# A change to a kernel

A Trainium2 kernel in raw Bass. Each change is traced through the code before it is run; then its result is given, and at the end why.

## The inputs

From the reference program:

~~~python
kernel_name = 'mk_seq_preln_d1_jaxref_r8_8eafc3'
~~~

The reference program's inputs, by name, type and shape:

~~~text
L0_attn_x: float32 [8, 512, 128]
L0_attn_in_proj_w: float32 [256, 128]
L0_attn_conv_w: float32 [128, 8]
L0_attn_conv_b: float32 [128]
L0_attn_x_proj_w: float32 [40, 128]
L0_attn_dt_proj_w: float32 [128, 8]
L0_attn_dt_proj_b: float32 [128]
L0_attn_A_log: float32 [128, 16]
L0_attn_D_param: float32 [128]
L0_attn_out_proj_w: float32 [128, 128]
L0_attn_ln1_g: float32 [128]
L0_attn_ln1_b: float32 [128]
L0_attn_ln2_g: float32 [128]
L0_attn_ln2_b: float32 [128]
L0_attn_w1: float32 [512, 128]
L0_attn_b1: float32 [512]
L0_attn_w2: float32 [128, 512]
L0_attn_b2: float32 [128]
L0_ffn_router_w: float32 [128, 8]
L0_ffn_w1: float32 [8, 128, 256]
L0_ffn_w2: float32 [8, 256, 128]
~~~

## The kernel

This version passes the check below. Parts that the changes do not touch are left out, as marked.

~~~python
import concourse.bass as bass
from concourse import mybir
from contextlib import ExitStack
FP32 = mybir.dt.float32
FP32R = mybir.dt.float32r
BF16 = mybir.dt.bfloat16
ALU = mybir.AluOpType
ACT = mybir.ActivationFunctionType
AX = mybir.AxisListType
NB, T, D = 8, 512, 128
P = 128
NT = T // P
NS = 16
KC = 8
HF = 4
NE, FE = 8, 2
PAIRS = NE // 2
WARM = 20
EPS_LN, EPS_TOP = 1e-5, 1e-9
EPS_PAIR = EPS_LN * EPS_LN / (1.0 + EPS_LN)
PAIR_GAIN = (1.0 + EPS_LN) ** -0.5
BCP = 96
V_CONVB, V_DTB, V_D, V_G1, V_B1, V_G2, V_B2, V_FB, V_ALOG = 0, 1, 2, 3, 4, 5, 6, 7, 11
NV = V_ALOG + NS
R_H, R_B = 4, 3
UNITS = [(b, 0, T) for b in range(NB - 1)] + [(NB - 1, 0, T // 2), (NB - 1, T // 2, T // 2)]
NU = len(UNITS)
FIRST_ROUND, ROUNDS = -2, NU + 3
LEAD = FIRST_ROUND + 1
def length(b):
    return UNITS[b][2]
def blocks(b):
    return UNITS[b][2] // P
def goes_on(b):
    return b < NU and UNITS[b][1] > 0
NORMS, FRONT, SCAN, MIDDLE, EXPERT, TAIL = range(6)
def stages(i):
    out = []
    for b in (i + 2, i + 1, i, i - 1, i - 2, i - 3):
        if not 0 <= b < NU:
            b = None
        out.append(b)
    return out
def rounds(body):
    for i in range(FIRST_ROUND, ROUNDS):
        body(i)
def mamba_moe(nc, x, vecs, in_wT, conv_rows, xbc_wT, xdt_w, dt_wT, out_wT, w1T, w2T, b2, router_w,
              moe_w1, moe_w2, identity, select, tie_limit, out):
    ctx = ExitStack()
    with ctx:
        def sb(name, shape, dt=FP32):
            return ctx.enter_context(nc.sbuf_tensor(name, shape, dt))
        def sem(name):
            return ctx.enter_context(nc.semaphore(name))
# ... lines 55 to 81 left out
        delta = sb("delta", [P, 2 * T])
        u = sb("u", [P, 2 * T])
        bc = sb("bc", [BCP, 2 * T], BF16)
# ... lines 85 to 108 left out
        x3T = [sb(f"x3T{k}", [P, T], FP32R) for k in range(2)]
# ... lines 110 to 124 left out
        def bank(name):
            return ctx.enter_context(nc.psum_tensor(name, [P, T], FP32))
        pBC = [bank(f"pBC{k}") for k in range(3)]
        pG = [bank("pG0"), bank("pG1")]
# ... lines 129 to 141 left out
        t1_mm, xnfull_done, xnhi_done, xnlo_done, conv_mm, xc_done = (
            sem("t1_mm"), sem("xnfull_done"), sem("xnhi_done"), sem("xnlo_done"), sem("conv_mm"), sem("xc_done"))
        convf_done, zw_split = sem("convf_done"), sem("zw_split")
        halohi_done, halolo_done = sem("halohi_done"), sem("halolo_done")
        z_mm, zs_done, bc_mm, bchi_done = sem("z_mm"), sem("zs_done"), sem("bc_mm"), sem("bchi_done")
        resid_done, midp_done, bc_done = sem("resid_done"), sem("midp_done"), sem("bc_done")
        delta_mm, delta_read, expd_done, lnd_done = sem("delta_mm"), sem("delta_read"), sem("expd_done"), sem("lnd_done")
        onepd_done, limit_done, g_done, glim_done, relu_e_done, delta_done, u_done = (
            sem("onepd_done"), sem("limit_done"), sem("g_done"), sem("glim_done"), sem("relu_e_done"),
            sem("delta_done"), sem("u_done"))
# ... lines 152 to 154 left out
        yg_done, out_mm, x1_done, xb_done, xx_done = sem("yg_done"), sem("out_mm"), sem("x1_done"), sem("xb_done"), sem("xx_done")
        t2_mm, x2T_done, hid_mm, hid_done, ffn_mm, res_done = (
            sem("t2_mm"), sem("x2T_done"), sem("hid_mm"), sem("hid_done"), sem("ffn_mm"), sem("res_done"))
        t3_mm, x3hi_done, x3T_done = sem("t3_mm"), sem("x3hi_done"), sem("x3T_done")
        m1w_split, rw_split = sem("m1w_split"), sem("rw_split")
        router_mm, rlog_done, rexp_done, rchain, cw_done = (
            sem("router_mm"), sem("rlog_done"), sem("rexp_done"), sem("rchain"), sem("cw_done"))
        ehid_mm, silu_done, eout_mm, ym_done, acc_done = (
            sem("ehid_mm"), sem("silu_done"), sem("eout_mm"), sem("ym_done"), sem("acc_done"))
# ... lines 164 to 167 left out
        crows = nc.dram_tensor("crows", (2, NS, T), FP32, kind="Internal").ap()
        def of(t, b):
            at = b % (t.shape[1] // T) * T
            return t[:, at:at + length(b)]
        def xu(b):
            at = UNITS[b][0] * T + UNITS[b][1]
            return xs[:, at:at + length(b)]
        def wide(t, b):
            return t[:, 0:length(b)]
        def weights(b):
            at = b % NB * NT * NE
            return cw[:, at:at + blocks(b) * NE]
        def tok(ap, j):
            return ap[:, j * D:(j + 1) * D]
        def B_bank(b, n):
            return pBC[(b * NS + n) % R_B]
        def state_at(st, m):
            return (st[SCAN], m) if m < NS else (st[FRONT], m - NS)
        def slot_in(st, busy, idle):
            return busy if st[SCAN] is not None else idle
        FRONT_LOADS = 9
        BACK_LOADS = 5
# ... lines 190 to 194 left out
        def _(sp):
            sp.dma_start(xs4[:, 0], xv[:, 0]).then_inc(x0_loaded, 16)
            sp.dma_start(vec[:, :], vecs).then_inc(w_loaded, 16)
            sp.dma_start(ident[:, :], identity).then_inc(w_loaded, 16)
            sp.dma_start(inw[:, :], in_wT).then_inc(w_loaded, 16)
            sp.dma_start(convb, conv_rows.unsqueeze(0).broadcast_to([P, KC, D])).then_inc(w_loaded, 16)
            sp.dma_start(xbcw[:, :], xbc_wT).then_inc(w_loaded, 16)
            sp.dma_start(xdtw[:, :], xdt_w).then_inc(w_loaded, 16)
            sp.dma_start(dtw[:, :], dt_wT).then_inc(w_loaded, 16)
            sp.dma_start(sel[:, :], select).then_inc(w_loaded, 16)
            sp.dma_start(tie[:, :], tie_limit).then_inc(w_loaded, 16)
            sp.dma_start(xs4[:, 1], xv[:, 1]).then_inc(x1_loaded, 16)
            sp.dma_start(rw[:, :], router_w).then_inc(wm_loaded, 16)
            sp.dma_start(m1w, moe_w1).then_inc(wm_loaded, 16)
            sp.dma_start(xs4[:, 2:NB], xv[:, 2:NB]).then_inc(xr_loaded, 16)
            sp.dma_start(outw[:, :], out_wT).then_inc(wb_loaded, 16)
            sp.dma_start(f1w[:, :], w1T).then_inc(wb_loaded, 16)
            sp.dma_start(f2w[:, :, :], w2T).then_inc(wb_loaded, 16)
            sp.dma_start(b2all[:, :], b2.broadcast_to([P, D])).then_inc(wb_loaded, 16)
            sp.dma_start(m2w[:, :, :, :], moe_w2).then_inc(wb_loaded, 16)
            for i in range(-1, ROUNDS):
                b = i + 1
                if b < NU:
                    sp.wait_ge(crow_done, b + 1)
                    if b >= 2:
                        sp.wait_ge(C_loaded[3], 16 * (b - 1))
                    sp.dma_start(crows[b % 2][:, 0:length(b)], crow[NS:2 * NS, 0:length(b)]).then_inc(crow_stored, 16)
                    sp.wait_ge(crow_stored, 16 * (b + 1))
                    for q in range(4):
                        if b >= 1 and q < 2:
                            sp.wait_ge(quad_added[q], 16 * b)
                        elif b >= 1:
                            sp.wait_ge(ysum_done, 2 * (b - 1) + q - 1)
                        sp.dma_start(hC[:, 4 * q:4 * q + 4, 0:length(b)],
                                     crows[b % 2:b % 2 + 1, 4 * q:4 * q + 4, 0:length(b)].broadcast_to([P, 4, length(b)])).then_inc(C_loaded[q], 16)
                b = i - 3
                if 0 <= b < NU:
                    sp.wait_ge(acc_done, (b + 1) * PAIRS)
                    batch, j = UNITS[b][0], UNITS[b][1] // P
                    sp.dma_start(ov[:, batch, j:j + blocks(b)], xs4[:, batch, j:j + blocks(b)]).then_inc(stored, 16)
            sp.wait_ge(stored, 16 * NU)
        HIDDEN_AT = [2, 4, 6, 8, 10, 12, 14, 16]
        SILU_AT = [3, 5, 7, 9, 11, 13, 15, 17]
        OUT_AT = [5, 7, 9, 11, 13, 15, 17, 19]
        ACT_WEIGHS = (0, 2, 4, 6)
        WEIGH_AT = [6, 8, 10, 12, 14, 16, 18, 20]
        CONV_AT = (14, 14, 14, 15, 15, 16, 16, 16)
        CONV_TERMS = ((0, 0), (1, 0), (0, 1))
        FFN_AT = (12, 12, 13, 13)
        BANK = dict(t1=0, conv=0, bc=0, delta=0, z=0, h3=1, t3=1, router=1, out=1, t2=1, h0=1, h1=1, h2=1, ffn=1)
        def z_bank(st):
            return slot_in(st, BANK["z"], 1 - BANK["z"])
        def ln_place(st, b):
            return wide(slot_in(st, pG[BANK["bc"]], lnd), b)
        def experts_at(slots, n, st):
            for e, slot in enumerate(slots):
                if slot < NS and slot == n and st[EXPERT] is not None:
                    yield st[EXPERT], e
                if slot >= NS and slot - NS == n and st[TAIL] is not None:
                    yield st[TAIL], e
        @block.tensor
        def _(pe):
            turns = [("t3", (1,), EXPERT, 1, x3T_done, 1, 1), ("out", (2,), MIDDLE, 1, x1_done, 1, 1),
                     ("delta", (3,), FRONT, 0, delta_read, 1, 1), ("router", (4,), EXPERT, 1, rlog_done, 1, 1),
                     ("z", (5,), FRONT, 0, zs_done, 1, 1), ("t2", (6,), MIDDLE, 1, x2T_done, 1, 1),
                     ("bc", (7,), FRONT, 0, glim_done, 1, 1), ("h0", (7,), MIDDLE, 1, hid_done, HF, 1),
                     ("h1", (8,), MIDDLE, 1, hid_done, HF, 2), ("h2", (9,), MIDDLE, 1, hid_done, HF, 3),
                     ("h3", (10,), MIDDLE, 1, hid_done, HF, 4), ("ffn", FFN_AT, MIDDLE, 1, res_done, 1, 1),
                     ("t1", (12,), NORMS, 0, xnfull_done, 1, 1), ("conv", CONV_AT, NORMS, 0, xc_done, 1, 1)]
            assert [(t[0], t[3]) for t in turns if t[3] != BANK[t[0]]] == []
            def bank_of(st, k):
                return z_bank(st) if turns[k][0] == "z" else turns[k][3]
            def wait_bank(i, k):
                for back in range(1, 2 * len(turns)):
                    j = k - back
                    r = i if j >= 0 else i - 1
                    if r < FIRST_ROUND:
                        return
                    _, _, stage, _, read, per, nth = turns[j % len(turns)]
                    b = stages(r)[stage]
                    if bank_of(stages(r), j % len(turns)) == bank_of(stages(i), k) and b is not None:
                        if read is glim_done and stages(r)[SCAN] is None:
                            read = resid_done
                        pe.wait_ge(read, b * per + nth)
                        return
            def transposes(b, dst, src, done):
                for j in range(blocks(b)):
                    last = nc.tensor.transpose(tok(dst, j), tok(src, j), ident[:, :])
                last.then_inc(done, 1)
            pe.wait_ge(w_loaded, 16 * FRONT_LOADS)
            nc.tensor.matmul(pG[0][:, 0:D], xdtw[:, :], dtw[:, :], start=True, stop=True).then_inc(deltaw_mm, 1)
            pe.wait_ge(deltaw_done, 1)
            def product(st, name, b, part):
                pg = pG[z_bank(st) if name == "z" else BANK[name]]
                if name == "router":
                    pe.wait_ge(x3T_done, b + 1)
                    if b == 0:
                        pe.wait_ge(rw_split, 2)
                    for j in range(blocks(b)):
                        for k, (a, w) in enumerate(((0, 0), (0, 1), (1, 0))):
                            last = nc.tensor.matmul(pg[:, j * NE:(j + 1) * NE], x3T[a][:, j * P:(j + 1) * P],
                                                    rwp[w][:, :], start=(k == 0), stop=(k == 2))
                    last.then_inc(router_mm, 1)
                elif name == "out":
# ... lines 299 to 301 left out
                    last.then_inc(out_mm, 1)
                elif name == "t1":
                    pe.wait_ge(norm_done[1], b + 1)
                    transposes(b, pg, xn1, t1_mm)
# ... lines 306 to 332 left out
                elif name == "delta":
                    pe.wait_ge(xc_done, b + 1)
                    nc.tensor.matmul(wide(pg, b), deltaw[:, :], of(xc, b), start=True, stop=True).then_inc(delta_mm, 1)
                elif name == "ffn":
                    if part >= blocks(b):
                        return
                    if part == 0:
                        pe.wait_ge(hid_done, HF * b + HF)
                    for k in range(HF):
                        last = nc.tensor.matmul(tok(pg, part), hid[:, k, part * P:(part + 1) * P], f2w[:, k, :],
# ... lines 343 to 345 left out
                else:
                    k = int(name[1])
                    if k == 0:
                        pe.wait_ge(x2T_done, b + 1)
                    nc.tensor.matmul(wide(pg, b), f1w[:, k * P:(k + 1) * P], wide(x2T, b), start=True, stop=True).then_inc(hid_mm, 1)
            def broadcast(row, bank, b, done):
                nc.tensor.matmul(wide(bank, b), sel[:, row:row + 1].broadcast_to([BCP, P]), of(bc, b), start=True, stop=True).then_inc(done, 1)
            def broadcast_B(b, n):
                if n == 0:
                    pe.wait_ge(bc_done, 2 * b + 2)
                if b * NS + n >= R_B:
                    pe.wait_ge(scan_done, b * NS + n - R_B + 1)
                broadcast(n, B_bank(b, n), b, B_mm)
            def expert_hidden(b, e):
                if e == 0:
                    pe.wait_ge(x3T_done, b + 1)
                    if b == 0:
                        pe.wait_ge(m1w_split, 2)
                for f in range(FE):
                    if b * NE + e >= 1:
                        pe.wait_ge(silu_done, b * NE * FE + e * FE + f - 1)
                    for k, (w, a) in enumerate(((0, 0), (1, 0), (0, 1))):
                        last = nc.tensor.matmul(wide(pH[f], b), m1wp[w][:, e, f * P:(f + 1) * P], wide(x3T[a], b),
                                                start=(k == 0), stop=(k == 2))
                    last.then_inc(ehid_mm, 1)
            def expert_out(b, e):
                pe.wait_ge(silu_done, b * NE * FE + e * FE + 2)
                if b * NE + e >= 1:
                    pe.wait_ge(ym_done, b * NE + e)
                for j in range(blocks(b)):
                    for f in range(FE):
                        last = nc.tensor.matmul(tok(pO, j), hm[:, (e % 2) * FE + f, j * P:(j + 1) * P], m2w[:, e, f, :],
                                                start=(f == 0), stop=(f == FE - 1))
                last.then_inc(eout_mm, 1)
            def experts(st, n):
                for b, e in experts_at(HIDDEN_AT, n, st):
                    expert_hidden(b, e)
                for b, e in experts_at(OUT_AT, n, st):
                    expert_out(b, e)
            def broadcasts_at(i, n):
                if i == LEAD:
                    return {13: (NS, NS + 1, NS + 2), 15: (NS + 3,)}.get(n, ())
                return () if i == LEAD + 1 and n < 2 else (n + 2,)
# ... lines 389 to 413 left out
        def _(act):
            act.wait_ge(w_loaded, 16 * FRONT_LOADS)
            act.wait_ge(deltaw_mm, 1)
            nc.scalar.activation(deltaw[:, :], pG[0][:, 0:D], ACT.Copy).then_inc(deltaw_done, 1)
            DECAYS_AFTER = {13: (16, 17, 18)}
            def decays_before(i):
                if i == NU - 2:
                    return {3: (10, 11, 12, 13, 14, 15), 14: (19, 20, 21), 15: (22, 23)}
                if i == NU - 1:
                    return {4: (8, 9, 10), 5: (11, 12), 10: (13, 14, 15)}
                if i == LEAD:
                    return {11: (16, 17), 13: (18,), 14: (19, 20, 21, 22, 23), 15: (24, 25)}
                return {3: (10, 11, 12, 13, 14, 15), 14: (19, 20, 21, 22, 23), 15: (24, 25)}
            def decay(b, n):
                if n == 0:
                    act.wait_ge(delta_done, b + 1)
                    if b == 0:
                        act.wait_ge(negA_done, 1)
                if b >= 1:
                    act.wait_ge(scan_done, (b - 1) * NS + n + 1)
                nc.scalar.activation(dA[:, n, 0:length(b)], of(delta, b), ACT.Exp,
                                     scale=negA[:, n:n + 1]).then_inc(dA_done, 1)
            def normalise(k, b, dst, src):
                h, q = (0, k) if k < 2 else (k, 0)
                act.wait_ge(shift_done[h], b + 1)
                for j in range(blocks(b)):
                    last = nc.scalar.activation(tok(dst, j), tok(src, j), ACT.Identity,
                                                scale=rstd[h][:, q, j:j + 1], bias=shift[h][:, q, j:j + 1])
                last.then_inc(norm_done[k], 1)
            def weigh(b, e):
                act.wait_ge(eout_mm, b * NE + e + 1)
                if e == 0:
                    act.wait_ge(cw_done, b + 1)
                if b * NE + e >= 1:
                    act.wait_ge(ym_done, b * NE + e)
                w = weights(b)
                for j in range(blocks(b)):
                    last = nc.scalar.activation(tok(ym[:, 0, :], j), tok(pO, j), ACT.Copy,
                                                scale=w[:, j * NE + e:j * NE + e + 1])
                last.then_inc(ym_done, 1)
            def gate(st, front):
                act.wait_ge(z_mm, front + 1)
                if front >= 2:
                    act.wait_ge(yg_done, front - 1)
                nc.scalar.activation(of(zs, front), wide(pG[z_bank(st)], front), ACT.Silu).then_inc(zs_done, 1)
            def weigh_even(st, n):
                for b, e in experts_at(WEIGH_AT, n, st):
                    if e in ACT_WEIGHS:
                        weigh(b, e)
            def normalise_input(norms):
                if norms >= 1:
                    act.wait_ge(xnhi_done, norms)
                    act.wait_ge(xnlo_done, norms)
                normalise(1, norms, xn1, xu(norms))
            def decays_and_silu(i, st, n):
# ... lines 469 to 473 left out
                for b, e in experts_at(SILU_AT, n, st):
                    for f in range(FE):
                        act.wait_ge(ehid_mm, b * NE * FE + e * FE + f + 1)
                        if b * NE + e >= 2:
                            act.wait_ge(eout_mm, b * NE + e - 1)
                        nc.scalar.activation(hm[:, (e % 2) * FE + f, 0:length(b)], wide(pH[f], b), ACT.Silu).then_inc(silu_done, 1)
                if n == 3:
                    for m in decays_before(i).get(n, ()):
# ... lines 482 to 484 left out
            def body(i):
                st = stages(i)
                norms, front, middle, expert = st[NORMS], st[FRONT], st[MIDDLE], st[EXPERT]
                for n in range(NS):
                    if norms is not None and n == (8 if i == LEAD else 11) and st[SCAN] is None:
# ... lines 490 to 492 left out
                    if norms is not None and n == (15 if i == LEAD else 11):
                        if norms >= 4:
                            act.wait_ge(x1_done, norms - 3)
                        normalise(0, norms, of(xa, norms), xu(norms))
                    if norms is not None and n == 12:
                        act.wait_ge(t1_mm, norms + 1)
                        if norms == 0:
                            act.wait_ge(gain1_done, 1)
                        nc.scalar.activation(wide(xn1, norms), wide(pG[BANK["t1"]], norms), ACT.Identity,
                                             scale=gain1[:, 0:1], bias=vec[:, V_B1:V_B1 + 1]).then_inc(xnfull_done, 1)
                        if norms == 0:
                            act.wait_ge(consts_set, 1)
                        else:
                            act.wait_ge(z_mm, norms)
                            act.wait_ge(conv_mm, norms)
                        act.wait_ge(xnfull_done, norms + 1)
                        if goes_on(norms):
                            at = length(norms - 1)
                            nc.scalar.activation(xnT[0][:, 0:KC - 1], xnT[0][:, at:at + KC - 1].bitcast(FP32), ACT.Copy).then_inc(halohi_done, 1)
                            act.wait_ge(halohi_done, sum(goes_on(k) for k in range(norms + 1)))
                        nc.scalar.activation(xnT[0][:, KC - 1:KC - 1 + length(norms)], wide(xn1, norms), ACT.Copy).then_inc(xnhi_done, 1)
                    if expert is not None and n == 1:
                        act.wait_ge(t3_mm, expert + 1)
                        if expert >= 1:
                            act.wait_ge(ehid_mm, expert * NE * FE)
                        nc.scalar.activation(wide(x3T[0], expert), wide(pG[BANK["t3"]], expert), ACT.Copy).then_inc(x3hi_done, 1)
                    if front is not None and n == 2:
                        act.wait_ge(conv_mm, front + 1)
                        if front >= 2:
                            act.wait_ge(ysum_done, 2 * front - 3)
                            act.wait_ge(u_done, front - 1)
                            act.wait_ge(delta_mm, front - 1)
                            act.wait_ge(bc_mm, front - 1)
                        nc.scalar.activation(of(xc, front), wide(pG[BANK["conv"]], front), ACT.Silu,
                                             bias=vec[:, V_CONVB:V_CONVB + 1]).then_inc(xc_done, 1)
                        if i == LEAD:
                            nc.scalar.activation(expA[:, :], vec[:, V_ALOG:V_ALOG + NS], ACT.Exp).then_inc(expA_done, 1)
                    if front is not None and n == 6 and i != LEAD:
                        gate(st, front)
                    if front is not None and n == 7:
                        act.wait_ge(bc_mm, front + 1)
                        if front >= 1:
                            act.wait_ge(crow_stored, 16 * front)
                        nc.scalar.activation(wide(crow, front), pG[BANK["bc"]][0:2 * NS, 0:length(front)], ACT.Copy).then_inc(crow_done, 1)
                        nc.scalar.activation(of(bc, front), pG[BANK["bc"]][0:BCP, 0:length(front)], ACT.Copy).then_inc(bchi_done, 1)
                    if n == 3:
                        decays_and_silu(i, st, n)
                    if front is not None and n == 3:
                        bias = vec[:, V_DTB:V_DTB + 1]
                        act.wait_ge(delta_mm, front + 1)
                        nc.scalar.activation(wide(expd, front), wide(pG[BANK["delta"]], front), ACT.Abs, bias=bias)
                        nc.scalar.activation(wide(reld, front), wide(pG[BANK["delta"]], front), ACT.Relu, bias=bias).then_inc(delta_read, 1)
                    if middle is not None and n == 6:
                        act.wait_ge(t2_mm, middle + 1)
                        nc.scalar.activation(wide(x2T, middle), wide(pG[BANK["t2"]], middle), ACT.Identity, scale=vec[:, V_G2:V_G2 + 1],
                                             bias=vec[:, V_B2:V_B2 + 1]).then_inc(x2T_done, 1)
                    if front is not None and n == 4:
                        act.wait_ge(delta_read, front + 1)
                        nc.scalar.activation(wide(expd, front), wide(expd, front), ACT.Exp, scale=-1.0).then_inc(expd_done, 1)
                    if front is not None and n == slot_in(st, 8, 4):
                        act.wait_ge(expd_done, front + 1)
                        if st[SCAN] is not None:
                            act.wait_ge(resid_done, front + 1)
                        nc.scalar.activation(ln_place(st, front), wide(expd, front), ACT.Ln, bias=1.0).then_inc(lnd_done, 1)
                        if front >= 2:
                            act.wait_ge(u_done, front - 1)
                        nc.scalar.activation(of(delta, front), wide(expd, front), ACT.Copy, bias=1.0).then_inc(onepd_done, 1)
                    if expert is not None and n == 5:
                        act.wait_ge(rlog_done, expert + 1)
                        nc.scalar.activation(rexp[:, 0:blocks(expert), :], rlog[:, 0:blocks(expert), :], ACT.Exp).then_inc(rexp_done, 1)
                    if middle is not None and n == 5:
                        if middle >= 1:
                            act.wait_ge(t3_mm, middle)
                        normalise(2, middle, xn2, x1)
                    if n != 3:
                        decays_and_silu(i, st, n)
                    if n != 14:
                        weigh_even(st, n)
                    if norms is not None and n == 10 and st[SCAN] is not None:
                        normalise_input(norms)
                    if middle is not None and 7 <= n < 7 + HF:
                        k = n - 7
                        act.wait_ge(hid_mm, middle * HF + k + 1)
                        if middle == 0:
                            act.wait_ge(m1w_split, 2)
                        nc.scalar.activation(hid[:, k, 0:length(middle)], wide(pG[BANK[f"h{k}"]], middle), ACT.Relu,
                                             bias=vec[:, V_FB + k:V_FB + k + 1]).then_inc(hid_done, 1)
                    if front is not None and n == 9:
                        act.wait_ge(resid_done, front + 1)
                        nc.scalar.activation(wide(midp, front)[64:96, :], wide(resid, front)[64:96, :], ACT.Copy).then_inc(midp_done, 1)
                        nc.scalar.activation(of(bc, front)[32:64, :], wide(resid, front)[32:64, :], ACT.Copy).then_inc(bc_done, 1)
                    for m in DECAYS_AFTER.get(n, ()) if i != LEAD else ():
                        b, m = state_at(st, m)
                        if b is not None:
                            decay(b, m)
                    if i == LEAD and n == 15:
                        gate(st, front)
                    if middle is not None and n == 15:
                        act.wait_ge(t2_mm, middle + 1)
                        normalise(3, middle, xn2, xu(middle))
            rounds(body)
        @block.vector
        def _(dve):
            for part in xnT:
                nc.vector.memset(part[:, 0:KC - 1].bitcast(FP32), 0.0)
            nc.vector.memset(neghalf[:, :, :], -0.5).then_inc(consts_set, 1)
            def split(parts, whole, done):
                nc.vector.tensor_copy(parts[0], whole).then_inc(done, 1)
                dve.wait_ge(done, 1)
                nc.vector.tensor_tensor(parts[1], whole, parts[0].bitcast(FP32), ALU.subtract).then_inc(done, 1)
            def statistics(k, b, src):
                for j in range(blocks(b)):
                    last = nc.vector.bn_stats(stat[k][:, j, :], tok(src, j))
                last.then_inc(stats_done[k], 1)
            def gather(k, b):
                dve.wait_ge(stats_done[k], b + 1)
                if b >= 1:
                    dve.wait_ge(shift_done[k], b)
                for j in range(blocks(b)):
                    last = nc.vector.bn_aggr(mv[k][:, j, :], stat[k][:, j, :])
                last.then_inc(mv_done[k], 1)
            def drive(b, n):
                if n == 0:
                    dve.wait_ge(u_done, b + 1)
                dve.wait_ge(B_mm, b * NS + n + 1)
                nc.vector.tensor_tensor(wide(B_bank(b, n), b), of(u, b), wide(B_bank(b, n), b), ALU.mult).then_inc(dBx_done, 1)
            def sum_pairs(b, q):
                a = 4 * q
                dve.wait_ge(hC_done, b * NS + 4 * q + 4)
                if q == 2:
                    dve.wait_ge(quad_added[1], 16 * (b + 1))
                nc.vector.tensor_tensor(hC[:, a:a + 2, 0:length(b)], hC[:, a:a + 2, 0:length(b)], hC[:, a + 2:a + 4, 0:length(b)], ALU.add).then_inc(quad_done, 1)
            def sum_quad(b, q):
                a = 4 * q
                dve.wait_ge(quad_done, 2 * b + q - 1)
                nc.vector.tensor_tensor(hC[:, a, 0:length(b)], hC[:, a, 0:length(b)], hC[:, a + 1, 0:length(b)], ALU.add).then_inc(quarter_done, 1)
            def sum_total(b, q):
                dve.wait_ge(quarter_done, 2 * b + q - 1)
                if q == 2:
                    if b >= 1:
                        dve.wait_ge(out_mm, b)
                    nc.vector.scalar_tensor_tensor(out=wide(ysum, b), in0=of(xc, b), scalar=vec[:, V_D:V_D + 1],
                                                   in1=hC[:, 4 * q, 0:length(b)], op0=ALU.mult, op1=ALU.add).then_inc(ysum_done, 1)
                else:
                    dve.wait_ge(ysum_done, 2 * b + q - 2)
                    nc.vector.tensor_tensor(wide(ysum, b), wide(ysum, b), hC[:, 4 * q, 0:length(b)],
                                            ALU.add).then_inc(ysum_done, 1)
            def router_head(b):
                dve.wait_ge(router_mm, b + 1)
                nt = blocks(b)
                logits = pG[BANK["router"]][:, 0:nt * NE].rearrange("p (j e) -> p j e", j=nt)
                nc.vector.tensor_reduce(rmax[:, 0:nt], logits, AX.X, ALU.max).then_inc(rchain, 1)
                dve.wait_ge(rchain, R_CHAIN * b + 1)
                nc.vector.tensor_tensor(rlog[:, 0:nt, :], logits, rmax[:, 0:nt].unsqueeze(2).broadcast_to([P, nt, NE]),
                                        ALU.subtract).then_inc(rlog_done, 1)
            def router_tail(b):
                count = [1]
                nt = blocks(b)
                def link(op):
                    count[0] += 1
                    op.then_inc(rchain, 1)
                    dve.wait_ge(rchain, R_CHAIN * b + count[0])
                def over_experts(t):
                    return t[:, 0:nt].unsqueeze(2).broadcast_to([P, nt, NE])
                dve.wait_ge(rexp_done, b + 1)
                link(nc.vector.tensor_tensor(pdif[:, 0:nt, :, :], rexp[:, 0:nt, :].unsqueeze(2).broadcast_to([P, nt, NE, NE]),
                                             rexp[:, 0:nt, :].unsqueeze(3).broadcast_to([P, nt, NE, NE]), ALU.subtract))
                before = pdif[:, 0:nt, :, :].rearrange("p t e j -> p t (e j)")
                link(nc.vector.tensor_tensor(before, before,
                                             tie[:, :].unsqueeze(1).broadcast_to([P, nt, NE * NE]), ALU.is_ge))
                nc.vector.tensor_reduce(rsum[:, 0:nt], rexp[:, 0:nt, :], AX.X, ALU.add)
                link(nc.vector.tensor_reduce(rank[:, 0:nt, :], pdif[:, 0:nt, :, :],
                                             AX.X, ALU.add))
                link(nc.vector.scalar_tensor_tensor(out=topp[:, 0:nt, :], in0=rank[:, 0:nt, :], scalar=2.0, in1=rexp[:, 0:nt, :],
                                                    op0=ALU.is_lt, op1=ALU.mult))
                link(nc.vector.tensor_reduce(tsum[:, 0:nt], topp[:, 0:nt, :], AX.X, ALU.add))
                link(nc.vector.scalar_tensor_tensor(out=tsafe[:, 0:nt], in0=rsum[:, 0:nt], scalar=EPS_TOP, in1=tsum[:, 0:nt],
                                                    op0=ALU.mult, op1=ALU.max))
                link(nc.vector.reciprocal(tinv[:, 0:nt], tsafe[:, 0:nt]))
                assert count[0] == R_CHAIN
                nc.vector.tensor_tensor(weights(b).rearrange("p (j e) -> p j e", j=nt), topp[:, 0:nt, :],
                                        over_experts(tinv), ALU.mult).then_inc(cw_done, 1)
            def weigh(b, e):
                dve.wait_ge(eout_mm, b * NE + e + 1)
                dve.wait_ge(ym_done, b * NE + e)
                if b * PAIRS + e // 2 >= 1:
                    dve.wait_ge(acc_done, b * PAIRS + e // 2)
                w = weights(b)
                for j in range(blocks(b)):
                    last = nc.vector.scalar_tensor_tensor(out=tok(ym[:, 1, :], j), in0=tok(pO, j), scalar=w[:, j * NE + e:j * NE + e + 1],
                                                          in1=tok(ym[:, 0, :], j), op0=ALU.mult, op1=ALU.add)
                last.then_inc(ym_done, 1)
            def body(i):
                st = stages(i)
                norms, front, scan, middle, expert = st[:TAIL]
                for n in range(NS):
                    b, m = state_at(st, n + 1)
                    if b is not None:
                        drive(b, m)
                    if middle is not None and n == 3:
                        dve.wait_ge(x1_done, middle + 1)
                        statistics(2, middle, wide(x1, middle))
                    if n == 0 and middle is not None:
                        sum_pairs(middle, 2)
                    if norms is not None and n == 4:
                        gather(0, norms)
                    if middle is not None and n == 15:
                        gather(3, middle)
                    if scan is not None:
                        dve.wait_ge(dBx_done, scan * NS + n + 1)
                        dve.wait_ge(dA_done, scan * NS + n + 1)
                        if NS * scan + n >= R_H:
                            dve.wait_ge(hC_done, scan * NS + n - R_H + 1)
                        if goes_on(scan):
                            dve.wait_ge(hC_done, (scan - 1) * NS + n + 1)
                        nc.vector.tensor_tensor_scan(hs[:, n % R_H, 0:length(scan)], dA[:, n, 0:length(scan)],
                                                     wide(B_bank(scan, n), scan),
                                                     carry[:, n:n + 1] if goes_on(scan) else 0.0,
                                                     ALU.mult, ALU.add).then_inc(scan_done, 1)
                    if middle is not None and n == 3:
                        gather(2, middle)
                    if n == 5 and expert is not None:
                        router_tail(expert)
                    if n == 8 and front is not None:
                        dve.wait_ge(crow_done, front + 1)
                        dve.wait_ge(bchi_done, front + 1)
                        nc.vector.tensor_tensor(wide(resid, front), pG[BANK["bc"]][0:BCP, 0:length(front)], of(bc, front),
                                                ALU.subtract).then_inc(resid_done, 1)
                    for b, e in experts_at(WEIGH_AT, n, st):
                        if e not in ACT_WEIGHS:
                            weigh(b, e)
                    if n == 0 and middle is not None:
                        sum_quad(middle, 2)
                        sum_total(middle, 2)
                        sum_pairs(middle, 3)
                        sum_quad(middle, 3)
                        sum_total(middle, 3)
                    if n == 1 and expert is not None:
                        dve.wait_ge(x3hi_done, expert + 1)
                        nc.vector.tensor_tensor(wide(x3T[1], expert), wide(pG[BANK["t3"]], expert), wide(x3T[0], expert).bitcast(FP32),
                                                ALU.subtract).then_inc(x3T_done, 1)
                    if n == 2 and middle is not None:
                        dve.wait_ge(out_mm, middle + 1)
                        if middle >= 1:
                            dve.wait_ge(xx_done, middle)
                            dve.wait_ge(norm_done[2], middle)
                        nc.vector.tensor_tensor(wide(x1, middle), of(xa, middle), wide(pG[BANK["out"]], middle), ALU.add).then_inc(x1_done, 1)
                    if n == 4:
                        if expert is not None:
                            router_head(expert)
                    if n == 11 and front is not None:
                        dve.wait_ge(midp_done, front + 1)
                        nc.vector.tensor_tensor(of(bc, front)[64:96, :], wide(resid, front)[64:96, :], wide(midp, front)[64:96, :],
                                                ALU.subtract).then_inc(bc_done, 1)
                    if n == slot_in(st, 9, 5) and front is not None:
                        dve.wait_ge(onepd_done, front + 1)
                        dve.wait_ge(lnd_done, front + 1)
                        g = ln_place(st, front)
                        nc.vector.scalar_tensor_tensor(out=g, in0=of(delta, front), scalar=-1.0, in1=g,
                                                       op0=ALU.add, op1=ALU.subtract).then_inc(g_done, 1)
                        dve.wait_ge(g_done, front + 1)
                        dve.wait_ge(limit_done, front + 1)
                        nc.vector.scalar_tensor_tensor(out=wide(lnd, front), in0=g, scalar=0.0, in1=of(u, front),
                                                       op0=ALU.max, op1=ALU.min).then_inc(glim_done, 1)
                    if n == 3 and norms is not None:
                        if i == FIRST_ROUND:
# ... lines 759 to 772 left out
                        dve.wait_ge(w_loaded, 16 * FRONT_LOADS)
                        nc.vector.tensor_scalar(gain1[:, :], vec[:, V_G1:V_G1 + 1], PAIR_GAIN, None,
                                                ALU.mult).then_inc(gain1_done, 1)
                        dve.wait_ge(convf_done, 1)
                        split([w[:, :, :] for w in convw], convf, convw_done)
                        split([w[:, :] for w in zw], inw[:, D:2 * D], zw_split)
                    if n == 14 and middle is not None:
                        dve.wait_ge(ffn_mm, middle + 1)
                        dve.wait_ge(xx_done, middle + 1)
                        nc.vector.tensor_tensor(xu(middle), xu(middle), wide(pG[BANK["ffn"]], middle), ALU.add).then_inc(res_done, 1)
                        dve.wait_ge(res_done, middle + 1)
                        statistics(3, middle, xu(middle))
            rounds(body)
        @block.gpsimd
        def _(pool):
            pool.wait_ge(consts_set, 1)
            def invert(k, b):
                pool.wait_ge(mv_done[k], b + 1)
                if b >= 1:
                    pool.wait_ge(norm_done[k], b)
                    if k == 0:
                        pool.wait_ge(norm_done[1], b)
                nt = blocks(b)
                eps = (EPS_LN, EPS_PAIR) if k == 0 else (EPS_LN,)
                for q, e in enumerate(eps):
                    nc.gpsimd.tensor_scalar(vare[k][:, q, 0:nt], mv[k][:, 0:nt, 1], e, 1.0, ALU.add, ALU.mult)
                nc.gpsimd.tensor_scalar(vare[k][:, len(eps), 0:nt], mv[k][:, 0:nt, 0], -1.0, 0.0, ALU.mult, ALU.add).then_inc(vare_done[k], 1)
                pool.wait_ge(vare_done[k], b + 1)
                nc.gpsimd.tensor_tensor(rstd[k][:, :, 0:nt], vare[k][:, 0:len(eps), 0:nt], neghalf[:, 0:len(eps), 0:nt], ALU.pow).then_inc(rstd_done[k], 1)
                pool.wait_ge(rstd_done[k], b + 1)
                nc.gpsimd.tensor_tensor(shift[k][:, :, 0:nt], rstd[k][:, :, 0:nt],
                                        vare[k][:, len(eps), 0:nt].unsqueeze(1).broadcast_to([P, len(eps), nt]),
                                        ALU.mult).then_inc(shift_done[k], 1)
            def add_pair(b, e):
                pool.wait_ge(ym_done, b * NE + e + 1)
                if b * PAIRS + e // 2 >= 1:
                    pool.wait_ge(acc_done, b * PAIRS + e // 2)
                nc.gpsimd.tensor_tensor(xu(b), xu(b), ym[:, 1, 0:length(b)], ALU.add).then_inc(acc_done, 1)
            def body(i):
                st = stages(i)
                norms, front, scan, middle = st[NORMS], st[FRONT], st[SCAN], st[MIDDLE]
                for n in range(NS):
                    if scan is not None and n in (8, 12):
# ... lines 816 to 855 left out
                    if n == slot_in(st, 10, 5) and front is not None:
                        pool.wait_ge(glim_done, front + 1)
                        pool.wait_ge(relu_e_done, front + 1)
                        nc.gpsimd.tensor_tensor(of(delta, front), wide(reld, front), wide(lnd, front), ALU.subtract).then_inc(delta_done, 1)
                        pool.wait_ge(delta_done, front + 1)
                        nc.gpsimd.tensor_tensor(of(u, front), of(delta, front), of(xc, front), ALU.mult).then_inc(u_done, 1)
                    if n == 15 and middle is not None:
                        invert(3, middle)
                    for b, e in experts_at(WEIGH_AT, n, st):
                        if e % 2 == 1:
                            add_pair(b, e)
                    if n == 12 and norms is not None:
                        pool.wait_ge(xnhi_done, norms + 1)
# ... lines 869 to 876 left out
R_CHAIN = 8
def kernel(**inputs):
# ... lines 879 to 884 left out
    columns = [g("conv_b"), g("dt_proj_b"), g("D_param"), g("ln1_g"), g("ln1_b"), g("ln2_g"), g("ln2_b")]
    columns += list(g("b1").reshape(HF, P))
    xp = g("x_proj_w")
    arrays = dict(
# ... lines 889 to 896 left out
        w1T=g("w1").T,
        w2T=g("w2").T.reshape(HF, P, D).transpose(1, 0, 2),
        b2=g("b2").reshape(1, D),
        router_w=a["L0_ffn_router_w"],
# ... lines 901 to 909 left out
    args = [nc.dram_tensor(f"in_{k}", v.shape, mybir.dt.from_np(v.dtype), kind="ExternalInput").ap()
            for k, v in arrays.items()]
    out = nc.dram_tensor("out_0", (NB, T, D), FP32, kind="ExternalOutput").ap()
# ... lines 913 to 916 left out
~~~

## The check

Each version is built for the chip and then run in the instruction-level simulator with its race detector on. The run must end, and the outputs must be finite and agree with the reference within bounds. A version can fail by a data race, a semaphore race, a deadlock, NaN or inf, wrong values, a read of memory that it has not written, or a refusal by the build. The simulator fills memory that was never written with NaN and refuses most reads of bytes that still belong to an earlier tile.

## Change 1, to the kernel above

~~~diff
--- before.py
+++ after.py
@@ -233,14 +233,14 @@
                     batch, j = UNITS[b][0], UNITS[b][1] // P
                     sp.dma_start(ov[:, batch, j:j + blocks(b)], xs4[:, batch, j:j + blocks(b)]).then_inc(stored, 16)
             sp.wait_ge(stored, 16 * NU)
-        HIDDEN_AT = [2, 4, 6, 8, 10, 12, 14, 16]
-        SILU_AT = [3, 5, 7, 9, 11, 13, 15, 17]
-        OUT_AT = [5, 7, 9, 11, 13, 15, 17, 19]
+        HIDDEN_AT = [0, 2, 4, 6, 8, 10, 12, 14]
+        SILU_AT = [1, 3, 5, 7, 9, 11, 13, 15]
+        OUT_AT = [3, 5, 7, 9, 11, 13, 15, 17]
         ACT_WEIGHS = (0, 2, 4, 6)
-        WEIGH_AT = [6, 8, 10, 12, 14, 16, 18, 20]
+        WEIGH_AT = [4, 6, 8, 10, 12, 14, 16, 18]
         CONV_AT = (14, 14, 14, 15, 15, 16, 16, 16)
         CONV_TERMS = ((0, 0), (1, 0), (0, 1))
-        FFN_AT = (12, 12, 13, 13)
+        FFN_AT = (10, 10, 11, 11)
         BANK = dict(t1=0, conv=0, bc=0, delta=0, z=0, h3=1, t3=1, router=1, out=1, t2=1, h0=1, h1=1, h2=1, ffn=1)
         def z_bank(st):
             return slot_in(st, BANK["z"], 1 - BANK["z"])
@@ -254,13 +254,14 @@
                     yield st[TAIL], e
         @block.tensor
         def _(pe):
-            turns = [("t3", (1,), EXPERT, 1, x3T_done, 1, 1), ("out", (2,), MIDDLE, 1, x1_done, 1, 1),
-                     ("delta", (3,), FRONT, 0, delta_read, 1, 1), ("router", (4,), EXPERT, 1, rlog_done, 1, 1),
-                     ("z", (5,), FRONT, 0, zs_done, 1, 1), ("t2", (6,), MIDDLE, 1, x2T_done, 1, 1),
-                     ("bc", (7,), FRONT, 0, glim_done, 1, 1), ("h0", (7,), MIDDLE, 1, hid_done, HF, 1),
-                     ("h1", (8,), MIDDLE, 1, hid_done, HF, 2), ("h2", (9,), MIDDLE, 1, hid_done, HF, 3),
-                     ("h3", (10,), MIDDLE, 1, hid_done, HF, 4), ("ffn", FFN_AT, MIDDLE, 1, res_done, 1, 1),
-                     ("t1", (12,), NORMS, 0, xnfull_done, 1, 1), ("conv", CONV_AT, NORMS, 0, xc_done, 1, 1)]
+            turns = [("router", (1,), EXPERT, 1, rlog_done, 1, 1), ("out", (2,), MIDDLE, 1, x1_done, 1, 1),
+                     ("delta", (3,), FRONT, 0, delta_read, 1, 1), ("z", (5,), FRONT, 0, zs_done, 1, 1),
+                     ("t2", (5,), MIDDLE, 1, x2T_done, 1, 1), ("h0", (6,), MIDDLE, 1, hid_done, HF, 1),
+                     ("bc", (7,), FRONT, 0, glim_done, 1, 1),
+                     ("h1", (7,), MIDDLE, 1, hid_done, HF, 2), ("h2", (8,), MIDDLE, 1, hid_done, HF, 3),
+                     ("h3", (9,), MIDDLE, 1, hid_done, HF, 4), ("ffn", FFN_AT, MIDDLE, 1, res_done, 1, 1),
+                     ("t1", (12,), NORMS, 0, xnfull_done, 1, 1), ("t3", (14,), MIDDLE, 1, x3T_done, 1, 1),
+                     ("conv", CONV_AT, NORMS, 0, xc_done, 1, 1)]
             assert [(t[0], t[3]) for t in turns if t[3] != BANK[t[0]]] == []
             def bank_of(st, k):
                 return z_bank(st) if turns[k][0] == "z" else turns[k][3]
@@ -511,11 +512,6 @@
                             nc.scalar.activation(xnT[0][:, 0:KC - 1], xnT[0][:, at:at + KC - 1].bitcast(FP32), ACT.Copy).then_inc(halohi_done, 1)
                             act.wait_ge(halohi_done, sum(goes_on(k) for k in range(norms + 1)))
                         nc.scalar.activation(xnT[0][:, KC - 1:KC - 1 + length(norms)], wide(xn1, norms), ACT.Copy).then_inc(xnhi_done, 1)
-                    if expert is not None and n == 1:
-                        act.wait_ge(t3_mm, expert + 1)
-                        if expert >= 1:
-                            act.wait_ge(ehid_mm, expert * NE * FE)
-                        nc.scalar.activation(wide(x3T[0], expert), wide(pG[BANK["t3"]], expert), ACT.Copy).then_inc(x3hi_done, 1)
                     if front is not None and n == 2:
                         act.wait_ge(conv_mm, front + 1)
                         if front >= 2:
@@ -542,7 +538,7 @@
                         act.wait_ge(delta_mm, front + 1)
                         nc.scalar.activation(wide(expd, front), wide(pG[BANK["delta"]], front), ACT.Abs, bias=bias)
                         nc.scalar.activation(wide(reld, front), wide(pG[BANK["delta"]], front), ACT.Relu, bias=bias).then_inc(delta_read, 1)
-                    if middle is not None and n == 6:
+                    if middle is not None and n == 5:
                         act.wait_ge(t2_mm, middle + 1)
                         nc.scalar.activation(wide(x2T, middle), wide(pG[BANK["t2"]], middle), ACT.Identity, scale=vec[:, V_G2:V_G2 + 1],
                                              bias=vec[:, V_B2:V_B2 + 1]).then_inc(x2T_done, 1)
@@ -557,10 +553,10 @@
                         if front >= 2:
                             act.wait_ge(u_done, front - 1)
                         nc.scalar.activation(of(delta, front), wide(expd, front), ACT.Copy, bias=1.0).then_inc(onepd_done, 1)
-                    if expert is not None and n == 5:
+                    if expert is not None and n == 3:
                         act.wait_ge(rlog_done, expert + 1)
                         nc.scalar.activation(rexp[:, 0:blocks(expert), :], rlog[:, 0:blocks(expert), :], ACT.Exp).then_inc(rexp_done, 1)
-                    if middle is not None and n == 5:
+                    if middle is not None and n == 4:
                         if middle >= 1:
                             act.wait_ge(t3_mm, middle)
                         normalise(2, middle, xn2, x1)
@@ -570,8 +566,8 @@
                         weigh_even(st, n)
                     if norms is not None and n == 10 and st[SCAN] is not None:
                         normalise_input(norms)
-                    if middle is not None and 7 <= n < 7 + HF:
-                        k = n - 7
+                    if middle is not None and 6 <= n < 6 + HF:
+                        k = n - 6
                         act.wait_ge(hid_mm, middle * HF + k + 1)
                         if middle == 0:
                             act.wait_ge(m1w_split, 2)
@@ -587,9 +583,14 @@
                             decay(b, m)
                     if i == LEAD and n == 15:
                         gate(st, front)
-                    if middle is not None and n == 15:
+                    if middle is not None and n == 13:
                         act.wait_ge(t2_mm, middle + 1)
                         normalise(3, middle, xn2, xu(middle))
+                    if middle is not None and n == 15:
+                        act.wait_ge(t3_mm, middle + 1)
+                        if middle >= 1:
+                            act.wait_ge(ehid_mm, middle * NE * FE)
+                        nc.scalar.activation(wide(x3T[0], middle), wide(pG[BANK["t3"]], middle), ACT.Copy).then_inc(x3hi_done, 1)
             rounds(body)
         @block.vector
         def _(dve):
@@ -696,7 +697,7 @@
                         sum_pairs(middle, 2)
                     if norms is not None and n == 4:
                         gather(0, norms)
-                    if middle is not None and n == 15:
+                    if middle is not None and n == 13:
                         gather(3, middle)
                     if scan is not None:
                         dve.wait_ge(dBx_done, scan * NS + n + 1)
@@ -711,7 +712,7 @@
                                                      ALU.mult, ALU.add).then_inc(scan_done, 1)
                     if middle is not None and n == 3:
                         gather(2, middle)
-                    if n == 5 and expert is not None:
+                    if n == 4 and expert is not None:
                         router_tail(expert)
                     if n == 8 and front is not None:
                         dve.wait_ge(crow_done, front + 1)
@@ -727,7 +728,7 @@
                         sum_pairs(middle, 3)
                         sum_quad(middle, 3)
                         sum_total(middle, 3)
-                    if n == 1 and expert is not None:
+                    if n == 0 and expert is not None:
                         dve.wait_ge(x3hi_done, expert + 1)
                         nc.vector.tensor_tensor(wide(x3T[1], expert), wide(pG[BANK["t3"]], expert), wide(x3T[0], expert).bitcast(FP32),
                                                 ALU.subtract).then_inc(x3T_done, 1)
@@ -737,7 +738,7 @@
                             dve.wait_ge(xx_done, middle)
                             dve.wait_ge(norm_done[2], middle)
                         nc.vector.tensor_tensor(wide(x1, middle), of(xa, middle), wide(pG[BANK["out"]], middle), ALU.add).then_inc(x1_done, 1)
-                    if n == 4:
+                    if n == 2:
                         if expert is not None:
                             router_head(expert)
                     if n == 11 and front is not None:
@@ -776,7 +777,7 @@
                         dve.wait_ge(convf_done, 1)
                         split([w[:, :, :] for w in convw], convf, convw_done)
                         split([w[:, :] for w in zw], inw[:, D:2 * D], zw_split)
-                    if n == 14 and middle is not None:
+                    if n == 12 and middle is not None:
                         dve.wait_ge(ffn_mm, middle + 1)
                         dve.wait_ge(xx_done, middle + 1)
                         nc.vector.tensor_tensor(xu(middle), xu(middle), wide(pG[BANK["ffn"]], middle), ALU.add).then_inc(res_done, 1)
@@ -859,7 +860,7 @@
                         nc.gpsimd.tensor_tensor(of(delta, front), wide(reld, front), wide(lnd, front), ALU.subtract).then_inc(delta_done, 1)
                         pool.wait_ge(delta_done, front + 1)
                         nc.gpsimd.tensor_tensor(of(u, front), of(delta, front), of(xc, front), ALU.mult).then_inc(u_done, 1)
-                    if n == 15 and middle is not None:
+                    if n == 13 and middle is not None:
                         invert(3, middle)
                     for b, e in experts_at(WEIGH_AT, n, st):
                         if e % 2 == 1:
~~~

### Trace

1. The hunks, in the diff's order.
   - Slot tables: HIDDEN_AT, SILU_AT, OUT_AT, WEIGH_AT and FFN_AT all move two slots earlier (pH, hm, pO, ym, pG[1]).
   - PE `turns`: router goes from slot 4 to slot 1 and heads the list. t3 goes from slot 1 EXPERT to slot 14 MIDDLE. t2 moves 6 to 5, and h0 to h3 move to 6..9. All stay on bank 1. z and bc keep slots 5 and 7.
   - ACT: the x3T[0] copy leaves n == 1 (EXPERT) for n == 15 (MIDDLE). x2T moves to 5, the rexp Exp to 3, normalise(2) to 4, the hid relus to 6..9 and normalise(3) to 13.
   - DVE: gather(3) moves to 13, router_tail to 4, the x3T[1] subtract to 0, router_head from 4 to 2, and the FFN residual add with statistics(3) to 12.
   - Pool: invert(3) moves to 13.

2. Units and rounds. `stages(i)` gives NORMS=i+2, FRONT=i+1, SCAN=i, MIDDLE=i-1, EXPERT=i-2, TAIL=i-3, and NU = 9. At i = 1, middle is 0 and expert is None. At i = 2, middle is 1 and expert is 0. At i = 10, middle is None and expert is 8.

3. The removed ACT block carried waits on `t3_mm` (expert+1) and `ehid_mm` (expert*NE*FE). Are they kept? The new block at n == 15 has both, with middle in place of expert. For middle = 1 it waits for ehid_mm >= 16, which is every hidden product of unit 0. Hidden e7 is now at PE slot 14 of the same round, so ACT at 15 can be served. The DVE write of x3T[1] waits for x3hi_done, whose increment follows that wait. The x3T overwrite is therefore ordered after its readers.

4. Does the t3 chain close within a round? DVE 12 waits for ffn_mm (PE 10, 11), then adds and does statistics(3). DVE 13 does gather(3), Pool 13 invert(3), ACT 13 normalise(3), PE 14 t3, ACT 15 the copy, and DVE 0 of the next round x3T[1]. PE's bank wait for t3 looks back past t1 (bank 0) to ffn, res_done. Each link points backwards in slots or to the same slot on another engine. xx_done is produced in left-out Pool lines, so its slot cannot be checked.

5. Could t2 at slot 5 hang behind z at slot 5? z takes bank 1 only when SCAN is None. At i = -1 middle is None, and at i = 9 front is None, so z in bank 1 never meets a t2. Otherwise t2's predecessor on bank 1 is out, read by x1_done at DVE 2. This place is closed by `slot_in` together with `stages`.

6. h0 to h3 are at 6..9 on both PE and ACT. h0 waits for x2T_done (ACT 5). bc at 7 waits for zs_done, which gate signals at ACT 6. ffn at 10 waits for hid_done HF*b+4 (ACT 9). These orders agree.

7. Expert tables. Hidden e0 at slot 0 waits for x3T_done, which is incremented late in DVE slot 0. That DVE slot needs B_mm for n+1 = 1, broadcast in the round before, and hC_done from Pool. For unit b, e0 waits for silu_done 16b-1, which comes from ACT slot 15. Out e7 falls at 17, so it is slot 1 of TAIL, and weigh e7 is at slot 2. Even weighs fall at 4, 8, 12 and 0, none at 14. No order here inverts.

8. Router chain, PE side. The predecessor in bank 1 of router (index 0) is found by looking back: conv (bank 0), then t3 of round i-1, MIDDLE, read by x3T_done. At i = 2 this is unit 0, so the wait is x3T_done >= 1, served by DVE slot 0 of round 2. Router is issued at slot 1 and router_mm reaches 1.

9. Next on PE is out (index 1, slot 2, MIDDLE). `wait_bank` with k = 1 and back = 1 gives j = 0, router, bank 1, with b = stages(2)[EXPERT] = 0. The wait is `pe.wait_ge(read, b * per + nth)`, that is rlog_done >= 1. This protects the logits in pG[1] from out's overwrite. Out for unit 1, which would raise out_mm to 2, cannot issue until DVE has increased rlog_done.

10. Who increments rlog_done, and where in DVE's stream? Only `router_head`, in its second instruction. It is now under `if n == 2:` in the DVE body. Just above it in the same slot stands `if n == 2 and middle is not None: dve.wait_ge(out_mm, middle + 1)`, followed by the x1 add. At i = 2, middle = 1, so DVE stops at out_mm >= 2 before it reaches router_head(0).

11. Can out_mm reach 2 some other way? `out_mm` is incremented only by the out product, once per unit. Unit 0's out in round 1 made it 1. That round had expert None, so its bank-1 look-back passed router (b None) and went on to the previous round. Unit 1's out is behind rlog_done >= 1 on PE. DVE is one in-order queue (strict FIFO by the Trainium skill's TensorE page), so router_head cannot pass the wait. PE waits for DVE and DVE for PE, a closed cycle. Before the change router_head sat at n == 4, after x1 at n == 2, and PE issued router after out, so the two orders agreed.

12. Is `wait_bank` really called before out? The PE body that calls it is left out. The function is defined for every turn, and the printed products contain no other bank wait, so the passing code must use it. If the wait were absent, out would overwrite the logits that DVE has yet to read, since DVE reads them only after out_mm. With the wait or without it, these lines are not right in this order.

13. Remaining places. ACT's rexp at 3 waits for rlog_done, and router_tail at DVE 4 waits for rexp_done; both would follow router_head and are only stalled by the cycle. ACT weigh e0 at 4 waits for cw_done from DVE 4, with no inversion. No new operand or shape appears, so nothing new is offered to the build to refuse.

14. Weighing. The cycle of step 11 is met in round 2, slot 2, on every schedule, because it rests on program order and semaphore counts. Nothing found earlier would race or give a wrong value. The forecast is that the run stops with PE waiting on rlog_done >= 1 and DVE on out_mm >= 2, and the other engines soon starve behind them.

Verdict before the run: it deadlocks (chance of passing: 3 in 100).

### Result

The version deadlocked.

~~~text
DeadlockException: Deadlock detected!
simulate(): machine quiescent with 18 timeline(s) still parked — deadlock:
  core 0 I-102: parked on SemWait { wait: SyncWait { sync_type: semaphore, id: 200, ant_name: Some("crow_done"), wait_mode: sem_ge_imm, wait_value: Some(4), wait_reg: None }, receive_overhead_ns: 0 }
  core 0 I-2866: parked on SemWait { wait: SyncWait { sync_type: semaphore, id: 194, ant_name: Some("ehid_mm"), wait_mode: sem_ge_imm, wait_value: Some(3), wait_reg: None }, receive_overhead_ns: 8 }
  core 0 I-4523: parked on SemWait { wait: SyncWait { sync_type: semaphore, id: 174, ant_name: Some("out_mm"), wait_mode: sem_ge_imm, wait_value: Some(2), wait_reg: None }, receive_overhead_ns: 11 }
[cut]
~~~

## Trying a fix

Steps 9 to 11 of the trace found this fault. The `out_mm` wait for 2 is DVE's stop before the unit 1 x1 add. `ehid_mm` 3 is ACT's silu of e1, and `crow_done` 4 is SP's unit 3, both starved. PE's line is cut. `router_head` must precede that add.

~~~diff
--- before.py
+++ after.py
@@ -739,5 +739,5 @@
                             dve.wait_ge(norm_done[2], middle)
                         nc.vector.tensor_tensor(wide(x1, middle), of(xa, middle), wide(pG[BANK["out"]], middle), ALU.add).then_inc(x1_done, 1)
-                    if n == 2:
+                    if n == 1:
                         if expert is not None:
                             router_head(expert)
~~~

With `router_head` in slot 1, DVE raises `rlog_done` before it waits for `out_mm`. Its own wait is for `router_mm`, which PE raises in slot 1 after `x3T_done` from DVE slot 0, so the orders of PE and DVE agree again. The `rchain` counts stay the same, since head still precedes tail. The remaining risk is a second fault in the moved FFN and normalisation chain, whose Pool slots are partly left out. A pass is likely. Chance of passing: 86 in 100.

The patched version passed the check.

The run confirms that no second fault of this check stood behind the first; the patched version was not run on a chip. The patch cures the cycle: DVE now releases the logits before its wait on `out_mm`. It adds no wait and keeps the rest of the change, giving up only slot 2 for `router_head`. Placing it in slot 2 above that wait would break the cycle too.

## Why change 1 failed

The code's program order and counts decide it: a bank's reader must release it without first waiting for the product that takes the bank next. The Trainium skill's PSUM page adds that VectorE's queue is strict FIFO. Before the change PE issued out in slot 2 and router in slot 4, and DVE did the x1 add and `router_head` in the same two slots. A chip would hang as well (not run).

The trace in hindsight. Steps 9 to 11 decided it. Step 6 has one false statement: "bc at 7 waits for zs_done, which gate signals at ACT 6". In the round `i = -1` z is in bank 1, so bc's bank 0 look-back reaches delta and `delta_read`, and gate runs at slot 15; from round 0 to 7 the statement holds. Step 12 inferred the left-out call of `wait_bank`; DVE parked on `out_mm` and ACT on `ehid_mm` agree with PE stopped at out in slot 2. Step 4 left the slot of `xx_done` open, and step 7's Pool `hC_done` rests on left-out lines. The patched version keeps the change's slots there and passes, which settles both doubts for the simulator.

To carry over. When turns that share a PSUM bank change order on the tensor queue, check that the reading engine releases the bank in that same order, also among blocks that share one slot number.
